# A change to a kernel

A Trainium2 kernel in Tile for eight cores. Each change is traced through the code before it is run; then its result is given, and at the end why.

## The inputs

From the reference program:

~~~python
kernel_name = 'mk_adaln_d1_jaxref_r8_f70f1d'
~~~

The reference program's inputs, by name, type and shape, before any split over the cores:

~~~text
L0_attn_q: bfloat16 [16, 256, 128]
L0_attn_Wq: bfloat16 [128, 128]
L0_attn_bq: bfloat16 [128]
L0_attn_Wk: bfloat16 [128, 128]
L0_attn_bk: bfloat16 [128]
L0_attn_Wv: bfloat16 [128, 128]
L0_attn_bv: bfloat16 [128]
L0_attn_Wo: bfloat16 [128, 128]
L0_attn_bo: bfloat16 [128]
L0_attn_rel_table: bfloat16 [129, 8]
L0_ffn_rw1: bfloat16 [128, 512]
L0_ffn_rb1: bfloat16 [512]
L0_ffn_rw2: bfloat16 [512, 8]
L0_ffn_rb2: bfloat16 [8]
L0_ffn_w1: bfloat16 [8, 128, 512]
L0_ffn_b1: bfloat16 [8, 512]
L0_ffn_w2: bfloat16 [8, 512, 128]
L0_ffn_b2: bfloat16 [8, 128]
L0_c: bfloat16 [16, 128]
L0_wmod: bfloat16 [128, 768]
~~~

## The kernel

This version passes the check below.

~~~python
import numpy as np
import ml_dtypes
import concourse.bass as bass
from concourse import mybir
AF = mybir.ActivationFunctionType
OP = mybir.AluOpType
F32 = mybir.dt.float32
BF = mybir.dt.bfloat16
CORES = ("core_a", "core_b", "hbm")
EPS = 1e-5
def input_shard_spec():
    return {"L0_attn_q": (CORES, None, None), "L0_c": (CORES, None)}
def _consts():
    p = np.arange(128)
    ident = np.eye(128, dtype=np.float32)
    maskq = (p[:, None] // 8 == np.arange(16)[None, :]).astype(np.float32)
    maskb = np.repeat(maskq, 32, axis=1)
    expand = np.zeros((128, 16, 8, 4), np.float32)
    for h in range(16):
        for d in range(8):
            expand[h * 8 + d, h, d, :] = 1.0
    maskr = (3 - (p[:, None] % 4) == np.arange(4)[None, :]).astype(np.float32)
    allc = np.concatenate([ident, expand.reshape(128, 512), maskr, maskb], axis=1)
    return allc.astype(ml_dtypes.bfloat16)
def kernel(tc, ins, outs):
    nc = tc.nc
    x, c = ins["L0_attn_q"], ins["L0_c"]
    cb_np = _consts()
    NCB = cb_np.shape[1]
    cb_d = nc.inline_tensor(cb_np, name="const_bf")
    sync, act, pool, dve, pe = nc.sync, nc.scalar, nc.gpsimd, nc.vector, nc.tensor
    ISQ = float(1.0 / np.sqrt(8.0))
    with tc.sbuf_pool(name="sb", bufs=1) as sb, tc.sbuf_pool(name="wk", bufs=2) as wk, \
            tc.psum_pool(name="psS", bufs=3) as psS, tc.psum_pool(name="psM", bufs=2) as psM, \
            tc.tile_pool(name="dr", bufs=1, space=bass.MemoryType.DRAM) as dr:
        def S_(name):
            return psS.tile([128, 1024], F32, name=name, tag="S")
        def M_(name, dt=F32, cols=512):
            return psM.tile([128, cols], dt, name=name, tag="M")
        def T_(name, shape, dt=F32):
            return sb.tile(shape, dt, name=name)
        act.preload_act_table_set("natural_log_exp_and_others")
        xt = T_("xt", [128, 2, 2, 128], BF)
        sync.dma_start(out=xt[:], in_=x[:, :, :].rearrange("b (p t) e -> p b t e", t=2))
        cT_in = T_("cT_in", [128, 2], BF)
        bqkv = T_("bqkv", [128, 3], BF)
        relT = T_("relT", [8, 129], BF)
        cb = T_("cb", [128, NCB], BF)
        wmod = T_("wmod", [128, 768], BF)
        wq, wkk, wv, wo = (T_(n, [128, 128], BF) for n in ("wq", "wkk", "wv", "wo"))
        with nc.allow_non_contiguous_dma(reason="small transposed tables"):
            act.dma_start(out=relT[:], in_=ins["L0_attn_rel_table"][:, :].rearrange("r d -> d r"))
            act.dma_start(out=cT_in[:], in_=c[:, :].rearrange("b e -> e b"))
            sync.dma_start(out=wmod[:], in_=ins["L0_wmod"][:, :])
            act.dma_start(out=cb[:], in_=cb_d[:, :])
            for i, n in enumerate(("bq", "bk", "bv")):
                sync.dma_start(out=bqkv[:, i:i + 1], in_=ins["L0_attn_" + n][:].rearrange("(e o) -> e o", o=1))
        for t, n in ((wq, "Wq"), (wkk, "Wk"), (wv, "Wv"), (wo, "Wo")):
            sync.dma_start(out=t[:], in_=ins["L0_attn_" + n][:, :])
        bo_row = T_("bo_row", [1, 128], BF)
        sync.dma_start(out=bo_row[:], in_=ins["L0_attn_bo"][:].rearrange("(o e) -> o e", o=1))
        b1x = T_("b1x", [128, 9, 128], BF)
        for cc in range(4):
            sync.dma_start(out=b1x[32 * cc:32 * cc + 1, 0:8, :],
                           in_=ins["L0_ffn_b1"][:, 128 * cc:128 * cc + 128].rearrange("(o k) f -> o k f", o=1))
            sync.dma_start(out=b1x[32 * cc:32 * cc + 1, 8, :],
                           in_=ins["L0_ffn_rb1"][128 * cc:128 * cc + 128].rearrange("(o f) -> o f", o=1))
        b2 = T_("b2", [8, 128], BF)
        sync.dma_start(out=b2[:], in_=ins["L0_ffn_b2"][:, :])
        rb2 = T_("rb2", [1, 8], BF)
        sync.dma_start(out=rb2[:], in_=ins["L0_ffn_rb2"][:].rearrange("(o e) -> o e", o=1))
        rw1 = T_("rw1", [128, 512], BF)
        sync.dma_start(out=rw1[:], in_=ins["L0_ffn_rw1"][:, :])
        rw2 = T_("rw2", [128, 4, 8], BF)
        sync.dma_start(out=rw2[:], in_=ins["L0_ffn_rw2"][:, :].rearrange("(c p) e -> p c e", p=128))
        w1 = T_("w1", [128, 8, 512], BF)
        w2 = T_("w2", [128, 8, 4, 128], BF)
        for e in range(0, 8, 2):
            sync.dma_start(out=w1[:, e:e + 2, :], in_=ins["L0_ffn_w1"][e:e + 2, :, :].rearrange("k e f -> e k f"))
            sync.dma_start(out=w2[:, e:e + 2], in_=ins["L0_ffn_w2"][e:e + 2, :, :].rearrange("k (c p) f -> p k c f", p=128))
        ident = cb[:, 0:128]
        expand = cb[:, 128:640].rearrange("p (h r) -> p h r", h=16)
        maskr = cb[:, 640:644]
        maskb = cb[:, 644:1156].rearrange("p (h n) -> p h n", h=16)
        epsT = T_("epsT", [128, 1])
        dve.memset(epsT[:], EPS)
        ones = T_("ones", [128, 512], BF)
        pool.memset(ones[:], 1.0)
        vA = T_("vA", [128, 4, 16, 9], BF)
        pool.memset(vA[:], 1.0)
        zz = T_("zz", [8, 192], BF)
        pool.memset(zz[:], 0.0)
        rext = T_("rext", [8, 512], BF)
        relF = T_("relF", [8, 2])
        act.activation(relF[:, 0:1], relT[:, 0:1], AF.Copy)
        act.activation(relF[:, 1:2], relT[:, 128:129], AF.Copy)
        act.activation(rext[:, 191:320], relT[:, :], AF.Copy)
        act.activation(rext[:, 0:191], zz[:, 0:191], AF.Identity, bias=relF[:, 0:1])
        act.activation(rext[:, 320:512], zz[:], AF.Identity, bias=relF[:, 1:2])
        rext_d = dr.tile([8, 512], BF, name="rext_d")
        act.dma_start(out=rext_d[:], in_=rext[:])
        MW = 496
        Mt = T_("Mt", [128, MW], BF)
        src = rext_d[:]
        for g in range(4):
            sk = bass.AP(tensor=src.tensor, offset=src.offset + 4 * g, ap=[[512, 8], [1, 4], [1, MW]])
            (act if g % 2 else sync).dma_start(out=Mt[32 * g:32 * g + 32, :], in_=sk)
        def ln_stats(src, n, name):
            st = T_(name + "_st", [128, n, 6])
            mv = T_(name + "_mv", [128, n, 2])
            for t in range(n):
                dve.bn_stats(st[:, t], src[:, t])
            for t in range(n):
                dve.bn_aggr(mv[:, t], st[:, t])
            rs = T_(name + "_rs", [128, n])
            act.activation(rs[:], mv[:, :, 1], AF.Ln, bias=epsT[:])
            act.activation(rs[:], rs[:], AF.Exp, scale=-0.5)
            return mv, rs
        xf = xt[:].rearrange("p b t e -> p (b t) e")
        mv1, rs1 = ln_stats(xf, 4, "ln1")
        xn = T_("xn", [128, 4, 128], BF)
        for t in range(4):
            dve.tensor_scalar(xn[:, t], xf[:, t], mv1[:, t, 0:1], rs1[:, t:t + 1], op0=OP.subtract, op1=OP.mult)
        sg = T_("sg", [128, 2])
        act.activation(sg[:], cT_in[:], AF.Exp, scale=-1.0)
        dve.tensor_scalar(sg[:], sg[:], 1.0, None, op0=OP.add)
        dve.reciprocal(sg[:], sg[:])
        sc = T_("sc", [128, 2], BF)
        dve.tensor_tensor(sc[:], sg[:], cT_in[:], op=OP.mult)
        pm = M_("pm")
        for i, k in enumerate((0, 1, 3, 4)):
            pe.matmul(pm[:, 2 * i:2 * i + 2], lhsT=wmod[:, 128 * k:128 * k + 128], rhs=sc[:], start=True, stop=True)
        modc = T_("modc", [128, 4, 2])
        dve.tensor_copy(modc[:], pm[:, 0:8].rearrange("p (k b) -> p k b", k=4))
        dve.tensor_scalar(modc[:, 1::2], modc[:, 1::2], 1.0, None, op0=OP.add)
        bqF = T_("bqF", [128, 3])
        dve.tensor_copy(bqF[:], bqkv[:])
        bkc = T_("bkc", [128, 1])
        dve.tensor_scalar(bkc[:], bqF[:, 1:2], ISQ, None, op0=OP.mult)
        pT = M_("pT", BF, 1024)
        for t in range(4):
            pe.transpose(pT[:, t * 128:(t + 1) * 128], xn[:, t], ident)
        hT = T_("hT", [128, 512], BF)
        for b in range(2):
            dve.tensor_scalar(hT[:, 256 * b:256 * b + 256].rearrange("e (p t) -> e t p", t=2),
                              pT[:, 256 * b:256 * b + 256].rearrange("e (t p) -> e t p", t=2),
                              modc[:, 1, b:b + 1], modc[:, 0, b:b + 1], op0=OP.mult, op1=OP.add)
        pq = M_("pq")
        pe.matmul(pq[:], lhsT=wq[:], rhs=hT[:], start=True, stop=True)
        qT = T_("qT", [128, 4, 4, 32], BF)
        pqv = pq[:].rearrange("p (k a q c) -> p k q a c", k=4, a=8, q=4)
        for g in range(4):
            o, i_ = qT[:, :, g].rearrange("p k (a c) -> p k a c", c=4), pqv[:, :, 3 - g]
            if g % 2 == 0:
                dve.tensor_scalar(o, i_, bqF[:, 0:1], None, op0=OP.add)
            else:
                act.activation(o, i_, AF.Identity, bias=bqF[:, 0:1])
        pk = M_("pk")
        pe.matmul(pk[:], lhsT=wkk[:], rhs=hT[:], start=True, stop=True)
        kT = T_("kT", [128, 512], BF)
        act.activation(kT[:], pk[:], AF.Identity, bias=bkc[:], scale=ISQ)
        qB = T_("qB", [128, 4, 4, 16, 32], BF)
        def mask_q(k):
            dve.tensor_tensor(qB[:, k], qT[:, k].unsqueeze(2).to_broadcast([128, 4, 16, 32]),
                              maskb.unsqueeze(1).to_broadcast([128, 4, 16, 32]), op=OP.mult)
        qR = T_("qR", [128, 16, 32, 4], BF)
        mask_q(0)
        for hh in range(2):
            pr = S_("pr")
            for h8 in range(8):
                for g in range(4):
                    pe.matmul(pr[32 * g:32 * g + 32, h8 * 128:(h8 + 1) * 128], lhsT=expand[:, hh * 8 + h8, :],
                              rhs=qT[:, :, g], start=True, stop=True, tile_position=(0, 32 * g))
            for j in range(2):
                dve.tensor_tensor(
                    qR[:, hh * 8 + 4 * j:hh * 8 + 4 * j + 4].rearrange("p h n c -> p (h n) c"),
                    pr[:, 512 * j:512 * j + 512].rearrange("p (n c) -> p n c", c=4),
                    maskr.unsqueeze(1).to_broadcast([128, 128, 4]), op=OP.mult)
        pvv = M_("pvv")
        for i in range(4):
            pe.matmul(pvv[:, i * 128:(i + 1) * 128], lhsT=hT[:, i * 128:(i + 1) * 128], rhs=wv[:], start=True, stop=True)
        dve.tensor_copy(vA[:, :, :, 0:8], pvv[:].rearrange("p (i h d) -> p i h d", i=4, h=16))
        for k in range(1, 4):
            mask_q(k)
        cT = T_("cT", [128, 512], BF)
        eTs = {}
        def unit(k, jh, gp):
            b, ah = k // 2, k % 2
            if (jh, gp) == (0, 0):
                eTs[k] = wk.tile([128, 2, 16, 4, 32], BF, name="eT")
            sp = S_("sp")
            for j in range(2):
                pe.matmul(sp[:, 512 * j:512 * j + 512], lhsT=kT[:, b * 256 + jh * 128:b * 256 + jh * 128 + 128],
                          rhs=qB[:, k, gp * 2 + j].rearrange("p h n -> p (h n)"), start=True, stop=False)
            for a in range(8):
                t0 = jh * 128 - 16 * (8 * ah + a) + 240
                for j in range(2):
                    g = gp * 2 + j
                    ov = sp[:, 512 * j:512 * j + 512].rearrange("p (h a c) -> p h a c", h=16, a=8)
                    pe.matmul(ov[:, :, a, :], lhsT=Mt[32 * g:32 * g + 32, t0:t0 + 128],
                              rhs=qR[32 * g:32 * g + 32, :, k * 8 + a, :],
                              start=False, stop=(a == 7), tile_position=(32 * g, 0))
            act.activation(eTs[k][:, jh, :, 2 * gp:2 * gp + 2, :].rearrange("p h g n -> p g h n"),
                           sp[:].rearrange("p (g h n) -> p g h n", g=2, h=16), AF.Exp)
        def context(k):
            b, eT = k // 2, eTs[k]
            pc = M_("pc")
            for h in range(16):
                for jh in range(2):
                    pe.matmul(pc[:, 9 * h:9 * h + 9], lhsT=eT[:, jh, h].rearrange("p g n -> p (g n)"),
                              rhs=vA[:, 2 * b + jh, h, :], start=(jh == 0), stop=(jh == 1))
            pcv = pc[:, 0:144].rearrange("p (h k) -> p h k", k=9)
            rc = wk.tile([128, 16], F32, name="rc")
            dve.reciprocal(rc[:], pcv[:, :, 8])
            cn = wk.tile([128, 16, 8], BF, name="cn")
            dve.tensor_tensor(cn[:], pcv[:, :, 0:8], rc[:].unsqueeze(2).to_broadcast([128, 16, 8]), op=OP.mult)
            pct = M_("pct", BF, 1024)
            pe.transpose(pct[:, 0:128], cn[:].rearrange("p h d -> p (h d)"), ident)
            cTv = cT[:, k * 128:k * 128 + 128].rearrange("p (a q c) -> p q a c", a=8, q=4)
            pcs = pct[:, 0:128].rearrange("p (g a c) -> p g a c", g=4, a=8)
            for g in range(4):
                dve.tensor_scalar(cTv[:, 3 - g], pcs[:, g], bqF[:, 2:3], None, op0=OP.add)
        gate = T_("gate", [128, 2, 2, 128])
        wog = T_("wog", [128, 2, 128], BF)
        bog = T_("bog", [1, 2, 128], BF)
        rgb = T_("rgb", [128, 2, 128])
        def gates():
            scr = T_("scr", [128, 2, 128], BF)
            pool.tensor_copy(scr[:], sc[:].unsqueeze(2).to_broadcast([128, 2, 128]))
            pg = M_("pg")
            for b in range(2):
                for i, k in enumerate((2, 5)):
                    pe.matmul(pg[:, (i * 2 + b) * 128:(i * 2 + b + 1) * 128], lhsT=scr[:, b, :],
                              rhs=wmod[:, 128 * k:128 * k + 128], start=True, stop=True)
            graw, gs, gneg = T_("graw", [128, 512]), T_("gs", [128, 512]), T_("gneg", [128, 512])
            dve.tensor_copy(graw[:], pg[:])
            dve.tensor_scalar(gs[:], graw[:], 0.0, 2.0, op0=OP.is_ge, op1=OP.mult)
            dve.tensor_scalar(gs[:], gs[:], -1.0, None, op0=OP.add)
            dve.tensor_scalar(gneg[:], graw[:], -1.0, 0.25, op0=OP.mult, op1=OP.max)
            pool.tensor_tensor(gneg[:], gneg[:], graw[:], op=OP.max) if False else \
                dve.tensor_tensor(gneg[:], gneg[:], graw[:], op=OP.max)
            pool.tensor_tensor(gate[:].rearrange("p a b e -> p (a b e)"), gs[:], gneg[:], op=OP.mult)
            for b in range(2):
                pool.tensor_tensor(wog[:, b], wo[:], gate[:, 0, b], op=OP.mult)
                pool.tensor_tensor(bog[:, b], bo_row[:], gate[0:1, 0, b], op=OP.mult)
            dve.reciprocal(rgb[:, 0], gate[:, 1, 0])
            dve.reciprocal(rgb[:, 1], gate[:, 1, 1])
        x1 = T_("x1", [128, 4, 128])
        h2 = T_("h2", [128, 512], BF)
        rs2 = {}
        def middle(b):
            pa = M_("pa")
            for t in range(2):
                o = pa[:, t * 128:(t + 1) * 128]
                pe.matmul(o, lhsT=cT[:, 256 * b:256 * b + 256].rearrange("p (n t) -> p t n", t=2)[:, t],
                          rhs=wog[:, b], start=True, stop=False)
                pe.matmul(o, lhsT=ones[0:1, 0:128], rhs=bog[:, b], start=False, stop=True)
            x1b = x1[:, 2 * b:2 * b + 2]
            dve.tensor_tensor(x1b, pa[:, 0:256].rearrange("p (t e) -> p t e", t=2), xt[:, b], op=OP.add)
            mv, rs = ln_stats(x1b, 2, "ln2_%d" % b)
            rs2[b] = rs
            x2 = T_("x2_%d" % b, [128, 2, 128], BF)
            for t in range(2):
                dve.tensor_scalar(x2[:, t], x1b[:, t], mv[:, t, 0:1], rs[:, t:t + 1], op0=OP.subtract, op1=OP.mult)
            pT2 = M_("pT2", BF, 1024)
            for t in range(2):
                pe.transpose(pT2[:, t * 128:(t + 1) * 128], x2[:, t], ident)
            dve.tensor_scalar(h2[:, 256 * b:256 * b + 256], pT2[:, 0:256],
                              modc[:, 3, b:b + 1], modc[:, 2, b:b + 1], op0=OP.mult, op1=OP.add)
        units = [(jh, gp) for jh in range(2) for gp in range(2)]
        for k in range(4):
            for i, (jh, gp) in enumerate(units):
                unit(k, jh, gp)
                if i == 1 and k > 0:
                    context(k - 1)
                    if k == 2:
                        middle(0)
            if k == 0:
                gates()
        context(3)
        middle(1)
        warm = T_("warm", [128, 1])
        act.activation(warm[:], rs2[1][:, 0:1], AF.Silu)
        def hidden(wsrc, e):
            sh = wk.tile([128, 4, 512], BF, name="sh", tag="sh")
            phs = [S_("ph"), S_("ph")]
            for cc in range(4):
                o = phs[cc // 2][:, 512 * (cc % 2):512 * (cc % 2) + 512]
                pe.matmul(o, lhsT=b1x[32 * cc:32 * cc + 1, e, :], rhs=ones[32 * cc:32 * cc + 1, :], start=True, stop=False,
                          tile_position=(32 * cc, 0))
            for cc in range(4):
                o = phs[cc // 2][:, 512 * (cc % 2):512 * (cc % 2) + 512]
                pe.matmul(o, lhsT=wsrc[:, 128 * cc:128 * cc + 128], rhs=h2[:], start=False, stop=True)
            for c2 in range(2):
                act.activation(sh[:, 2 * c2:2 * c2 + 2].rearrange("p c n -> p (c n)"), phs[c2][:], AF.Silu)
            return sh
        we = T_("we", [128, 4, 8])
        acc = T_("acc", [128, 4, 128])
        def router(sr):
            pl = M_("pl")
            for t in range(4):
                for cc in range(4):
                    pe.matmul(pl[:, 8 * t:8 * t + 8], lhsT=sr[:, cc, 128 * t:128 * t + 128], rhs=rw2[:, cc, :],
                              start=(cc == 0), stop=False)
                pe.matmul(pl[:, 8 * t:8 * t + 8], lhsT=ones[0:1, 0:128], rhs=rb2[:], start=False, stop=True)
            lg, mx = T_("lg", [128, 4, 8]), T_("mx", [128, 4, 8])
            dve.tensor_copy(lg[:].rearrange("p t e -> p (t e)"), pl[:, 0:32])
            for t in range(4):
                dve.max(mx[:, t], lg[:, t])
            dd, p1, p2, w_b = (T_(n, [128, 4, k]) for n, k in (("dd", 1), ("p1", 1), ("p2", 1), ("w_b", 8)))
            dve.tensor_tensor(dd[:], mx[:, :, 1:2], mx[:, :, 0:1], op=OP.subtract)
            act.activation(p2[:], dd[:], AF.Tanh, scale=0.5)
            dve.tensor_scalar(p1[:], p2[:], -0.5, 0.5, op0=OP.mult, op1=OP.add)
            dve.tensor_scalar(p2[:], p2[:], 0.5, 0.5, op0=OP.mult, op1=OP.add)
            dve.tensor_tensor(we[:], lg[:], mx[:, :, 0:1].to_broadcast([128, 4, 8]), op=OP.is_ge)
            dve.tensor_tensor(w_b[:], lg[:], mx[:, :, 1:2].to_broadcast([128, 4, 8]), op=OP.is_ge)
            dve.tensor_tensor(w_b[:], w_b[:], we[:], op=OP.subtract)
            dve.tensor_tensor(we[:], we[:], p1[:].to_broadcast([128, 4, 8]), op=OP.mult)
            dve.tensor_tensor(w_b[:], w_b[:], p2[:].to_broadcast([128, 4, 8]), op=OP.mult)
            dve.tensor_tensor(we[:], we[:], w_b[:], op=OP.add)
            web = T_("web", [128, 4, 8], BF)
            dve.tensor_copy(web[:], we[:])
            pw = M_("pw", BF, 1024)
            for t in range(4):
                pe.transpose(pw[0:8, 128 * t:128 * t + 128], web[:, t], ident)
            weT = T_("weT", [8, 512], BF)
            dve.tensor_copy(weT[:], pw[0:8, 0:512])
            pB = M_("pB")
            for t in range(4):
                pe.matmul(pB[:, 128 * t:128 * t + 128], lhsT=weT[:, 128 * t:128 * t + 128], rhs=b2[:], start=True, stop=True)
            for b in range(2):
                pool.tensor_tensor(acc[:, 2 * b:2 * b + 2], x1[:, 2 * b:2 * b + 2],
                                   rgb[:, b].unsqueeze(1).to_broadcast([128, 2, 128]), op=OP.mult)
            dve.tensor_tensor(acc[:].rearrange("p t e -> p (t e)"), acc[:].rearrange("p t e -> p (t e)"), pB[:], op=OP.add)
        mine = T_("mine", [128, 4, 128], BF)
        def second(sh, e):
            py = M_("py")
            for t in range(4):
                for cc in range(4):
                    pe.matmul(py[:, 128 * t:128 * t + 128], lhsT=sh[:, cc, 128 * t:128 * t + 128],
                              rhs=w2[:, e, cc], start=(cc == 0), stop=(cc == 3))
            for t in range(4):
                dve.scalar_tensor_tensor(acc[:, t], py[:, 128 * t:128 * t + 128], we[:, t, e:e + 1], acc[:, t],
                                         op0=OP.mult, op1=OP.add)
                if e == 7 and t % 2 == 1:
                    b = t // 2
                    dve.tensor_tensor(mine[:, 2 * b:2 * b + 2], acc[:, 2 * b:2 * b + 2],
                                      gate[:, 1, b].unsqueeze(1).to_broadcast([128, 2, 128]), op=OP.mult)
        sr = hidden(rw1[:], 8)
        prev = hidden(w1[:, 0], 0)
        router(sr)
        for e in range(1, 8):
            cur = hidden(w1[:, e], e)
            second(prev, e - 1)
            prev = cur
        second(prev, 7)
        every = T_("every", [128, 8, 512], BF)
        with tc.collective(replica_groups=[list(range(8))], shared_outs=[every[:]], sems=1) as cc_:
            (recv,) = cc_.sems
            inc = cc_.remote_dma_broadcast_einops(every[:], mine[:].rearrange("p t e -> p (t e)"), remote_sem=recv,
                                                  repeat="R p f -> S p R f")
            cc_.wait_inc(recv, inc, acquire=[every[:]])
        for b in range(2):
            sync.dma_start(out=outs[0][:, :, :].rearrange("(r b) (p t) e -> b p r (t e)", b=2, t=2)[b],
                           in_=every[:, :, 256 * b:256 * b + 256])
~~~

## The check

Each version is built for the chip and then run in the instruction-level simulator with its race detector on. The run must end, and the outputs must be finite and agree with the reference within bounds. A version can fail by a data race, a semaphore race, a deadlock, NaN or inf, wrong values, a read of memory that it has not written, or a refusal by the build. The simulator fills memory that was never written with NaN and refuses most reads of bytes that still belong to an earlier tile. Tile gives a tile its slot at its first write; tiles of one tag take their slots in the order in which the code first writes them, while other ready work may be reordered; a deadlock over slots is found when the kernel is built.

## Change 1, to the kernel above

~~~diff
--- before.py
+++ after.py
@@ -49,14 +49,28 @@
         wmod = T_("wmod", [128, 768], BF)
         wq, wkk, wv, wo = (T_(n, [128, 128], BF) for n in ("wq", "wkk", "wv", "wo"))
         with nc.allow_non_contiguous_dma(reason="small transposed tables"):
+            act.dma_start(out=cT_in[:], in_=c[:, :].rearrange("b e -> e b"))
             act.dma_start(out=relT[:], in_=ins["L0_attn_rel_table"][:, :].rearrange("r d -> d r"))
-            act.dma_start(out=cT_in[:], in_=c[:, :].rearrange("b e -> e b"))
             sync.dma_start(out=wmod[:], in_=ins["L0_wmod"][:, :])
             act.dma_start(out=cb[:], in_=cb_d[:, :])
+            sync.dma_start(out=wq[:], in_=ins["L0_attn_Wq"][:, :])
+            sync.dma_start(out=wkk[:], in_=ins["L0_attn_Wk"][:, :])
             for i, n in enumerate(("bq", "bk", "bv")):
                 sync.dma_start(out=bqkv[:, i:i + 1], in_=ins["L0_attn_" + n][:].rearrange("(e o) -> e o", o=1))
-        for t, n in ((wq, "Wq"), (wkk, "Wk"), (wv, "Wv"), (wo, "Wo")):
-            sync.dma_start(out=t[:], in_=ins["L0_attn_" + n][:, :])
+        sync.dma_start(out=wv[:], in_=ins["L0_attn_Wv"][:, :])
+        sync.dma_start(out=wo[:], in_=ins["L0_attn_Wo"][:, :])
+        rext = T_("rext", [8, 512], BF)
+        pool.tensor_copy(rext[:, 191:320], relT[:, :])
+        pool.tensor_copy(rext[:, 0:191], relT[:, 0:1].to_broadcast([8, 191]))
+        pool.tensor_copy(rext[:, 320:512], relT[:, 128:129].to_broadcast([8, 192]))
+        rext_d = dr.tile([8, 512], BF, name="rext_d")
+        sync.dma_start(out=rext_d[:], in_=rext[:])
+        MW = 496
+        Mt = T_("Mt", [128, MW], BF)
+        src = rext_d[:]
+        for g in range(4):
+            sk = bass.AP(tensor=src.tensor, offset=src.offset + 4 * g, ap=[[512, 8], [1, 4], [1, MW]])
+            sync.dma_start(out=Mt[32 * g:32 * g + 32, :], in_=sk)
         bo_row = T_("bo_row", [1, 128], BF)
         sync.dma_start(out=bo_row[:], in_=ins["L0_attn_bo"][:].rearrange("(o e) -> o e", o=1))
         b1x = T_("b1x", [128, 9, 128], BF)
@@ -88,45 +102,36 @@
         pool.memset(ones[:], 1.0)
         vA = T_("vA", [128, 4, 16, 9], BF)
         pool.memset(vA[:], 1.0)
-        zz = T_("zz", [8, 192], BF)
-        pool.memset(zz[:], 0.0)
-        rext = T_("rext", [8, 512], BF)
-        relF = T_("relF", [8, 2])
-        act.activation(relF[:, 0:1], relT[:, 0:1], AF.Copy)
-        act.activation(relF[:, 1:2], relT[:, 128:129], AF.Copy)
-        act.activation(rext[:, 191:320], relT[:, :], AF.Copy)
-        act.activation(rext[:, 0:191], zz[:, 0:191], AF.Identity, bias=relF[:, 0:1])
-        act.activation(rext[:, 320:512], zz[:], AF.Identity, bias=relF[:, 1:2])
-        rext_d = dr.tile([8, 512], BF, name="rext_d")
-        act.dma_start(out=rext_d[:], in_=rext[:])
-        MW = 496
-        Mt = T_("Mt", [128, MW], BF)
-        src = rext_d[:]
-        for g in range(4):
-            sk = bass.AP(tensor=src.tensor, offset=src.offset + 4 * g, ap=[[512, 8], [1, 4], [1, MW]])
-            (act if g % 2 else sync).dma_start(out=Mt[32 * g:32 * g + 32, :], in_=sk)
-        def ln_stats(src, n, name):
-            st = T_(name + "_st", [128, n, 6])
-            mv = T_(name + "_mv", [128, n, 2])
-            for t in range(n):
+        nhalf = T_("nhalf", [128, 2])
+        pool.memset(nhalf[:], -0.5)
+        def ln(src, name, on_pool):
+            st, mv, rs = T_(name + "_st", [128, 2, 6]), T_(name + "_mv", [128, 2, 2]), T_(name + "_rs", [128, 2])
+            for t in range(2):
                 dve.bn_stats(st[:, t], src[:, t])
-            for t in range(n):
+            for t in range(2):
                 dve.bn_aggr(mv[:, t], st[:, t])
-            rs = T_(name + "_rs", [128, n])
-            act.activation(rs[:], mv[:, :, 1], AF.Ln, bias=epsT[:])
-            act.activation(rs[:], rs[:], AF.Exp, scale=-0.5)
-            return mv, rs
-        xf = xt[:].rearrange("p b t e -> p (b t) e")
-        mv1, rs1 = ln_stats(xf, 4, "ln1")
-        xn = T_("xn", [128, 4, 128], BF)
-        for t in range(4):
-            dve.tensor_scalar(xn[:, t], xf[:, t], mv1[:, t, 0:1], rs1[:, t:t + 1], op0=OP.subtract, op1=OP.mult)
+            if on_pool:
+                dve.tensor_scalar(rs[:], mv[:, :, 1], EPS, None, op0=OP.add)
+                pool.tensor_tensor(rs[:], rs[:], nhalf[:], op=OP.pow)
+            else:
+                act.activation(rs[:], mv[:, :, 1], AF.Ln, bias=epsT[:])
+                act.activation(rs[:], rs[:], AF.Exp, scale=-0.5)
+            xn = T_(name + "_xn", [128, 2, 128], BF)
+            for t in range(2):
+                dve.tensor_scalar(xn[:, t], src[:, t], mv[:, t, 0:1], rs[:, t:t + 1], op0=OP.subtract, op1=OP.mult)
+            return xn
+        def burn(n, lhsT, rhs, cols):
+            wm = S_("wm")
+            for i in range(n):
+                pe.matmul(wm[:, 0:cols], lhsT=lhsT, rhs=rhs, start=True, stop=True)
+        burn(5, xt[:, 0, 0], xt[:].rearrange("p b t e -> p (b t e)"), 512)
         sg = T_("sg", [128, 2])
         act.activation(sg[:], cT_in[:], AF.Exp, scale=-1.0)
         dve.tensor_scalar(sg[:], sg[:], 1.0, None, op0=OP.add)
         dve.reciprocal(sg[:], sg[:])
         sc = T_("sc", [128, 2], BF)
         dve.tensor_tensor(sc[:], sg[:], cT_in[:], op=OP.mult)
+        xn0 = ln(xt[:, 0], "ln1_0", False)
         pm = M_("pm")
         for i, k in enumerate((0, 1, 3, 4)):
             pe.matmul(pm[:, 2 * i:2 * i + 2], lhsT=wmod[:, 128 * k:128 * k + 128], rhs=sc[:], start=True, stop=True)
@@ -134,54 +139,71 @@
         dve.tensor_copy(modc[:], pm[:, 0:8].rearrange("p (k b) -> p k b", k=4))
         dve.tensor_scalar(modc[:, 1::2], modc[:, 1::2], 1.0, None, op0=OP.add)
         bqF = T_("bqF", [128, 3])
-        dve.tensor_copy(bqF[:], bqkv[:])
+        pool.tensor_copy(bqF[:], bqkv[:])
         bkc = T_("bkc", [128, 1])
-        dve.tensor_scalar(bkc[:], bqF[:, 1:2], ISQ, None, op0=OP.mult)
-        pT = M_("pT", BF, 1024)
-        for t in range(4):
-            pe.transpose(pT[:, t * 128:(t + 1) * 128], xn[:, t], ident)
+        pool.tensor_scalar(bkc[:], bqF[:, 1:2], ISQ, None, op0=OP.mult)
+        maskrF = T_("maskrF", [128, 4])
+        pool.tensor_copy(maskrF[:], maskr)
         hT = T_("hT", [128, 512], BF)
-        for b in range(2):
-            dve.tensor_scalar(hT[:, 256 * b:256 * b + 256].rearrange("e (p t) -> e t p", t=2),
-                              pT[:, 256 * b:256 * b + 256].rearrange("e (t p) -> e t p", t=2),
+        qT = T_("qT", [128, 4, 4, 32], BF)
+        kT = T_("kT", [128, 512], BF)
+        def project(b, xn, both):
+            pT = M_("pT", BF, 1024)
+            for t in range(2):
+                pe.transpose(pT[:, t * 128:(t + 1) * 128], xn[:, t], ident)
+            if both:
+                burn(2, xn[:, 0], ones[:], 512)
+            hb = hT[:, 256 * b:256 * b + 256]
+            dve.tensor_scalar(hb.rearrange("e (p t) -> e t p", t=2), pT[:, 0:256].rearrange("e (t p) -> e t p", t=2),
                               modc[:, 1, b:b + 1], modc[:, 0, b:b + 1], op0=OP.mult, op1=OP.add)
-        pq = M_("pq")
-        pe.matmul(pq[:], lhsT=wq[:], rhs=hT[:], start=True, stop=True)
-        qT = T_("qT", [128, 4, 4, 32], BF)
-        pqv = pq[:].rearrange("p (k a q c) -> p k q a c", k=4, a=8, q=4)
-        for g in range(4):
-            o, i_ = qT[:, :, g].rearrange("p k (a c) -> p k a c", c=4), pqv[:, :, 3 - g]
-            if g % 2 == 0:
-                dve.tensor_scalar(o, i_, bqF[:, 0:1], None, op0=OP.add)
+            pqk = M_("pqk")
+            pe.matmul(pqk[:, 0:256], lhsT=wq[:], rhs=hb, start=True, stop=True)
+            pe.matmul(pqk[:, 256:512], lhsT=wkk[:], rhs=hb, start=True, stop=True)
+            if both:
+                burn(4, wq[:], hb, 256)
+            pqv = pqk[:, 0:256].rearrange("p (k a q c) -> p k q a c", k=2, a=8, q=4)
+            for g in range(4):
+                o, i_ = qT[:, 2 * b:2 * b + 2, g].rearrange("p k (a c) -> p k a c", c=4), pqv[:, :, 3 - g]
+                if both and g % 2:
+                    act.activation(o, i_, AF.Identity, bias=bqF[:, 0:1])
+                else:
+                    dve.tensor_scalar(o, i_, bqF[:, 0:1], None, op0=OP.add)
+            if both:
+                act.activation(kT[:, 256 * b:256 * b + 256], pqk[:, 256:512], AF.Identity, bias=bkc[:], scale=ISQ)
             else:
-                act.activation(o, i_, AF.Identity, bias=bqF[:, 0:1])
-        pk = M_("pk")
-        pe.matmul(pk[:], lhsT=wkk[:], rhs=hT[:], start=True, stop=True)
-        kT = T_("kT", [128, 512], BF)
-        act.activation(kT[:], pk[:], AF.Identity, bias=bkc[:], scale=ISQ)
+                dve.tensor_scalar(kT[:, 256 * b:256 * b + 256], pqk[:, 256:512], ISQ, bkc[:], op0=OP.mult, op1=OP.add)
         qB = T_("qB", [128, 4, 4, 16, 32], BF)
-        def mask_q(k):
-            dve.tensor_tensor(qB[:, k], qT[:, k].unsqueeze(2).to_broadcast([128, 4, 16, 32]),
-                              maskb.unsqueeze(1).to_broadcast([128, 4, 16, 32]), op=OP.mult)
+        def mask_q(k, gp):
+            dve.tensor_tensor(qB[:, k, 2 * gp:2 * gp + 2], qT[:, k, 2 * gp:2 * gp + 2].unsqueeze(2).to_broadcast([128, 2, 16, 32]),
+                              maskb.unsqueeze(1).to_broadcast([128, 2, 16, 32]), op=OP.mult)
         qR = T_("qR", [128, 16, 32, 4], BF)
-        mask_q(0)
-        for hh in range(2):
+        def rel_q(b, both):
             pr = S_("pr")
-            for h8 in range(8):
+            for h in range(16):
                 for g in range(4):
-                    pe.matmul(pr[32 * g:32 * g + 32, h8 * 128:(h8 + 1) * 128], lhsT=expand[:, hh * 8 + h8, :],
-                              rhs=qT[:, :, g], start=True, stop=True, tile_position=(0, 32 * g))
-            for j in range(2):
-                dve.tensor_tensor(
-                    qR[:, hh * 8 + 4 * j:hh * 8 + 4 * j + 4].rearrange("p h n c -> p (h n) c"),
-                    pr[:, 512 * j:512 * j + 512].rearrange("p (n c) -> p n c", c=4),
-                    maskr.unsqueeze(1).to_broadcast([128, 128, 4]), op=OP.mult)
-        pvv = M_("pvv")
-        for i in range(4):
-            pe.matmul(pvv[:, i * 128:(i + 1) * 128], lhsT=hT[:, i * 128:(i + 1) * 128], rhs=wv[:], start=True, stop=True)
-        dve.tensor_copy(vA[:, :, :, 0:8], pvv[:].rearrange("p (i h d) -> p i h d", i=4, h=16))
-        for k in range(1, 4):
-            mask_q(k)
+                    pe.matmul(pr[32 * g:32 * g + 32, h * 64:h * 64 + 64], lhsT=expand[:, h, :],
+                              rhs=qT[:, 2 * b:2 * b + 2, g], start=True, stop=True, tile_position=(0, 32 * g))
+            if both:
+                burn(4, wq[:], qT[:, 0:2].rearrange("p k g n -> p (k g n)"), 256)
+            prv = pr[:].rearrange("p (h n c) -> p h n c", h=16, c=4)
+            qv = qR[:, :, 16 * b:16 * b + 16, :]
+            if both:
+                for c4 in range(4):
+                    act.activation(qv[:, 8:16, :, c4], prv[:, 8:16, :, c4], AF.Copy, scale=maskrF[:, c4:c4 + 1])
+            for i in range(1 if both else 2):
+                dve.tensor_tensor(qv[:, 8 * i:8 * i + 8], prv[:, 8 * i:8 * i + 8],
+                                  maskr.unsqueeze(1).unsqueeze(1).to_broadcast([128, 8, 16, 4]), op=OP.mult)
+        def values(b):
+            pvv = M_("pvv")
+            for i in range(2):
+                pe.matmul(pvv[:, i * 128:(i + 1) * 128], lhsT=hT[:, b * 256 + i * 128:b * 256 + (i + 1) * 128],
+                          rhs=wv[:], start=True, stop=True)
+            dve.tensor_copy(vA[:, 2 * b:2 * b + 2, :, 0:8], pvv[:, 0:256].rearrange("p (i h d) -> p i h d", i=2, h=16))
+        project(0, xn0, True)
+        rel_q(0, True)
+        mask_q(0, 0)
+        mask_q(0, 1)
+        values(0)
         cT = T_("cT", [128, 512], BF)
         eTs = {}
         def unit(k, jh, gp):
@@ -237,8 +259,7 @@
             dve.tensor_scalar(gs[:], graw[:], 0.0, 2.0, op0=OP.is_ge, op1=OP.mult)
             dve.tensor_scalar(gs[:], gs[:], -1.0, None, op0=OP.add)
             dve.tensor_scalar(gneg[:], graw[:], -1.0, 0.25, op0=OP.mult, op1=OP.max)
-            pool.tensor_tensor(gneg[:], gneg[:], graw[:], op=OP.max) if False else \
-                dve.tensor_tensor(gneg[:], gneg[:], graw[:], op=OP.max)
+            dve.tensor_tensor(gneg[:], gneg[:], graw[:], op=OP.max)
             pool.tensor_tensor(gate[:].rearrange("p a b e -> p (a b e)"), gs[:], gneg[:], op=OP.mult)
             for b in range(2):
                 pool.tensor_tensor(wog[:, b], wo[:], gate[:, 0, b], op=OP.mult)
@@ -257,109 +278,120 @@
                 pe.matmul(o, lhsT=ones[0:1, 0:128], rhs=bog[:, b], start=False, stop=True)
             x1b = x1[:, 2 * b:2 * b + 2]
             dve.tensor_tensor(x1b, pa[:, 0:256].rearrange("p (t e) -> p t e", t=2), xt[:, b], op=OP.add)
-            mv, rs = ln_stats(x1b, 2, "ln2_%d" % b)
-            rs2[b] = rs
-            x2 = T_("x2_%d" % b, [128, 2, 128], BF)
-            for t in range(2):
-                dve.tensor_scalar(x2[:, t], x1b[:, t], mv[:, t, 0:1], rs[:, t:t + 1], op0=OP.subtract, op1=OP.mult)
+            x2 = ln(x1b, "ln2_%d" % b, True)
+            rs2[b] = x2
             pT2 = M_("pT2", BF, 1024)
             for t in range(2):
                 pe.transpose(pT2[:, t * 128:(t + 1) * 128], x2[:, t], ident)
             dve.tensor_scalar(h2[:, 256 * b:256 * b + 256], pT2[:, 0:256],
                               modc[:, 3, b:b + 1], modc[:, 2, b:b + 1], op0=OP.mult, op1=OP.add)
         units = [(jh, gp) for jh in range(2) for gp in range(2)]
+        fill = {
+            (0, 0): lambda: (mask_q(1, 0), mask_q(1, 1)),
+            (0, 3): lambda: project(1, ln(xt[:, 1], "ln1_1", False), False),
+            (1, 1): lambda: (context(0), rel_q(1, False)),
+            (1, 2): lambda: (mask_q(2, 0), mask_q(2, 1), values(1)),
+            (1, 3): gates,
+            (2, 1): lambda: (context(1), mask_q(3, 0), mask_q(3, 1)),
+            (2, 2): lambda: middle(0),
+            (3, 1): lambda: context(2),
+        }
         for k in range(4):
             for i, (jh, gp) in enumerate(units):
                 unit(k, jh, gp)
-                if i == 1 and k > 0:
-                    context(k - 1)
-                    if k == 2:
-                        middle(0)
-            if k == 0:
-                gates()
+                if (k, i) in fill:
+                    fill[k, i]()
         context(3)
-        middle(1)
         warm = T_("warm", [128, 1])
-        act.activation(warm[:], rs2[1][:, 0:1], AF.Silu)
-        def hidden(wsrc, e):
-            sh = wk.tile([128, 4, 512], BF, name="sh", tag="sh")
-            phs = [S_("ph"), S_("ph")]
+        act.activation(warm[:], eTs[3][:, 1, 15, 3, 31:32], AF.Silu)
+        def hidden(wsrc, e, b):
+            sh = wk.tile([128, 4, 256], BF, name="sh", tag="sh", bufs=3)
+            ph = S_("ph")
+            hb = h2[:, 256 * b:256 * b + 256]
+            for cc in (0, 2, 1, 3):
+                pe.matmul(ph[:, 256 * cc:256 * cc + 256], lhsT=b1x[32 * cc:32 * cc + 1, e, :], rhs=ones[32 * cc:32 * cc + 1, 0:256],
+                          start=(cc % 2 == 0), stop=False, tile_position=(32 * cc, 0))
             for cc in range(4):
-                o = phs[cc // 2][:, 512 * (cc % 2):512 * (cc % 2) + 512]
-                pe.matmul(o, lhsT=b1x[32 * cc:32 * cc + 1, e, :], rhs=ones[32 * cc:32 * cc + 1, :], start=True, stop=False,
-                          tile_position=(32 * cc, 0))
-            for cc in range(4):
-                o = phs[cc // 2][:, 512 * (cc % 2):512 * (cc % 2) + 512]
-                pe.matmul(o, lhsT=wsrc[:, 128 * cc:128 * cc + 128], rhs=h2[:], start=False, stop=True)
-            for c2 in range(2):
-                act.activation(sh[:, 2 * c2:2 * c2 + 2].rearrange("p c n -> p (c n)"), phs[c2][:], AF.Silu)
+                pe.matmul(ph[:, 256 * cc:256 * cc + 256], lhsT=wsrc[:, 128 * cc:128 * cc + 128], rhs=hb,
+                          start=False, stop=(cc % 2 == 1))
+            act.activation(sh[:].rearrange("p c n -> p (c n)"), ph[:], AF.Silu)
             return sh
         we = T_("we", [128, 4, 8])
         acc = T_("acc", [128, 4, 128])
-        def router(sr):
+        def router(sr, b):
             pl = M_("pl")
-            for t in range(4):
+            for t in range(2):
                 for cc in range(4):
                     pe.matmul(pl[:, 8 * t:8 * t + 8], lhsT=sr[:, cc, 128 * t:128 * t + 128], rhs=rw2[:, cc, :],
                               start=(cc == 0), stop=False)
                 pe.matmul(pl[:, 8 * t:8 * t + 8], lhsT=ones[0:1, 0:128], rhs=rb2[:], start=False, stop=True)
-            lg, mx = T_("lg", [128, 4, 8]), T_("mx", [128, 4, 8])
-            dve.tensor_copy(lg[:].rearrange("p t e -> p (t e)"), pl[:, 0:32])
-            for t in range(4):
+            nm = "_%d" % b
+            lg, mx = T_("lg" + nm, [128, 2, 8]), T_("mx" + nm, [128, 2, 8])
+            dve.tensor_copy(lg[:].rearrange("p t e -> p (t e)"), pl[:, 0:16])
+            for t in range(2):
                 dve.max(mx[:, t], lg[:, t])
-            dd, p1, p2, w_b = (T_(n, [128, 4, k]) for n, k in (("dd", 1), ("p1", 1), ("p2", 1), ("w_b", 8)))
+            dd, p1, p2, w_b = (T_(n + nm, [128, 2, k]) for n, k in (("dd", 1), ("p1", 1), ("p2", 1), ("w_b", 8)))
+            web_ = we[:, 2 * b:2 * b + 2]
             dve.tensor_tensor(dd[:], mx[:, :, 1:2], mx[:, :, 0:1], op=OP.subtract)
             act.activation(p2[:], dd[:], AF.Tanh, scale=0.5)
+            dve.tensor_tensor(web_, lg[:], mx[:, :, 0:1].to_broadcast([128, 2, 8]), op=OP.is_ge)
+            dve.tensor_tensor(w_b[:], lg[:], mx[:, :, 1:2].to_broadcast([128, 2, 8]), op=OP.is_ge)
+            dve.tensor_tensor(w_b[:], w_b[:], web_, op=OP.subtract)
             dve.tensor_scalar(p1[:], p2[:], -0.5, 0.5, op0=OP.mult, op1=OP.add)
             dve.tensor_scalar(p2[:], p2[:], 0.5, 0.5, op0=OP.mult, op1=OP.add)
-            dve.tensor_tensor(we[:], lg[:], mx[:, :, 0:1].to_broadcast([128, 4, 8]), op=OP.is_ge)
-            dve.tensor_tensor(w_b[:], lg[:], mx[:, :, 1:2].to_broadcast([128, 4, 8]), op=OP.is_ge)
-            dve.tensor_tensor(w_b[:], w_b[:], we[:], op=OP.subtract)
-            dve.tensor_tensor(we[:], we[:], p1[:].to_broadcast([128, 4, 8]), op=OP.mult)
-            dve.tensor_tensor(w_b[:], w_b[:], p2[:].to_broadcast([128, 4, 8]), op=OP.mult)
-            dve.tensor_tensor(we[:], we[:], w_b[:], op=OP.add)
-            web = T_("web", [128, 4, 8], BF)
-            dve.tensor_copy(web[:], we[:])
+            dve.tensor_tensor(web_, web_, p1[:].to_broadcast([128, 2, 8]), op=OP.mult)
+            dve.tensor_tensor(w_b[:], w_b[:], p2[:].to_broadcast([128, 2, 8]), op=OP.mult)
+            dve.tensor_tensor(web_, web_, w_b[:], op=OP.add)
+            web = T_("web" + nm, [128, 2, 8], BF)
+            dve.tensor_copy(web[:], web_)
             pw = M_("pw", BF, 1024)
-            for t in range(4):
+            for t in range(2):
                 pe.transpose(pw[0:8, 128 * t:128 * t + 128], web[:, t], ident)
-            weT = T_("weT", [8, 512], BF)
-            dve.tensor_copy(weT[:], pw[0:8, 0:512])
+            weT = T_("weT" + nm, [8, 256], BF)
+            dve.tensor_copy(weT[:], pw[0:8, 0:256])
             pB = M_("pB")
-            for t in range(4):
+            for t in range(2):
                 pe.matmul(pB[:, 128 * t:128 * t + 128], lhsT=weT[:, 128 * t:128 * t + 128], rhs=b2[:], start=True, stop=True)
-            for b in range(2):
-                pool.tensor_tensor(acc[:, 2 * b:2 * b + 2], x1[:, 2 * b:2 * b + 2],
-                                   rgb[:, b].unsqueeze(1).to_broadcast([128, 2, 128]), op=OP.mult)
-            dve.tensor_tensor(acc[:].rearrange("p t e -> p (t e)"), acc[:].rearrange("p t e -> p (t e)"), pB[:], op=OP.add)
-        mine = T_("mine", [128, 4, 128], BF)
-        def second(sh, e):
+            ab = acc[:, 2 * b:2 * b + 2]
+            pool.tensor_tensor(ab, x1[:, 2 * b:2 * b + 2], rgb[:, b].unsqueeze(1).to_broadcast([128, 2, 128]), op=OP.mult)
+            dve.tensor_tensor(ab, ab, pB[:, 0:256].rearrange("p (t e) -> p t e", t=2), op=OP.add)
+        mine = [T_("mine%d" % b, [128, 2, 128], BF) for b in range(2)]
+        def second(sh, e, b):
             py = M_("py")
-            for t in range(4):
+            for t in range(2):
                 for cc in range(4):
                     pe.matmul(py[:, 128 * t:128 * t + 128], lhsT=sh[:, cc, 128 * t:128 * t + 128],
                               rhs=w2[:, e, cc], start=(cc == 0), stop=(cc == 3))
-            for t in range(4):
-                dve.scalar_tensor_tensor(acc[:, t], py[:, 128 * t:128 * t + 128], we[:, t, e:e + 1], acc[:, t],
+            for t in range(2):
+                T = 2 * b + t
+                dve.scalar_tensor_tensor(acc[:, T], py[:, 128 * t:128 * t + 128], we[:, T, e:e + 1], acc[:, T],
                                          op0=OP.mult, op1=OP.add)
-                if e == 7 and t % 2 == 1:
-                    b = t // 2
-                    dve.tensor_tensor(mine[:, 2 * b:2 * b + 2], acc[:, 2 * b:2 * b + 2],
-                                      gate[:, 1, b].unsqueeze(1).to_broadcast([128, 2, 128]), op=OP.mult)
-        sr = hidden(rw1[:], 8)
-        prev = hidden(w1[:, 0], 0)
-        router(sr)
-        for e in range(1, 8):
-            cur = hidden(w1[:, e], e)
-            second(prev, e - 1)
+            if e == 7:
+                dve.tensor_tensor(mine[b][:], acc[:, 2 * b:2 * b + 2],
+                                  gate[:, 1, b].unsqueeze(1).to_broadcast([128, 2, 128]), op=OP.mult)
+        def gather(b):
+            every = T_("every%d" % b, [128, 8, 256], BF)
+            with tc.collective(replica_groups=[list(range(8))], shared_outs=[every[:]], sems=1) as cc_:
+                (recv,) = cc_.sems
+                inc = cc_.remote_dma_broadcast_einops(every[:], mine[b][:].rearrange("p t e -> p (t e)"), remote_sem=recv,
+                                                      repeat="R p f -> S p R f")
+                cc_.wait_inc(recv, inc, acquire=[every[:]])
+            sync.dma_start(out=outs[0][:, :, :].rearrange("(r b) (p t) e -> b p r (t e)", b=2, t=2)[b], in_=every[:])
+        sr0 = hidden(rw1[:], 8, 0)
+        prev = (hidden(w1[:, 0], 0, 0), 0, 0)
+        router(sr0, 0)
+        middle(1)
+        items = [(e, 0) for e in range(1, 8)] + [("r", 1)] + [(e, 1) for e in range(8)]
+        sr1 = None
+        for e, b in items:
+            if e == "r":
+                sr1 = hidden(rw1[:], 8, 1)
+                continue
+            cur = (hidden(w1[:, e], e, b), e, b)
+            second(*prev)
+            if prev[1:] == (7, 0):
+                router(sr1, 1)
+                gather(0)
             prev = cur
-        second(prev, 7)
-        every = T_("every", [128, 8, 512], BF)
-        with tc.collective(replica_groups=[list(range(8))], shared_outs=[every[:]], sems=1) as cc_:
-            (recv,) = cc_.sems
-            inc = cc_.remote_dma_broadcast_einops(every[:], mine[:].rearrange("p t e -> p (t e)"), remote_sem=recv,
-                                                  repeat="R p f -> S p R f")
-            cc_.wait_inc(recv, inc, acquire=[every[:]])
-        for b in range(2):
-            sync.dma_start(out=outs[0][:, :, :].rearrange("(r b) (p t) e -> b p r (t e)", b=2, t=2)[b],
-                           in_=every[:, :, 256 * b:256 * b + 256])
+        second(*prev)
+        gather(1)
~~~

### Trace

**Step 1. The diff in order.**
- DMA hunk: reorders the loads and moves `rext`, `rext_d` and `Mt` earlier. `rext` is now filled by three `pool.tensor_copy`. `zz` and `relF` go.
- LN hunk: `ln_stats` becomes `ln(src, name, on_pool)` over 2 tiles, with `nhalf` and a Pool `pow`. `burn` writes tag S.
- PSUM tags M (1 bank, 2 bufs) and S (2 banks, 3 bufs).
- Gates hunk: the dead `if False` goes.
- Loop hunk: a `fill` table replaces the inline calls; `warm` reads `eTs[3]`.
- `hidden(wsrc, e, b)`: one S tile holds four 256-column pieces; `sh` has 3 bufs.
- `router`, `second` and `gather` work per half, with two collectives and separate `mine`/`every` tiles.

**Step 2. `rext` and `Mt`.** Writes cover columns 191..319, 0..190 and 320..511, so all 512 are written. `relT` arrives by `act.dma_start` ahead of them. The operands are SBUF on Pool, which is legal. Each `Mt` read spans at most offset 12 + 3 + 495 = 510 within a 512 row. Tile orders the `rext_d` store before the four loads through the DRAM tile. Closed.

**Step 3. LayerNorm and burns.** For `on_pool`, `rs` = var + EPS, then `pow` with `nhalf` (memset -0.5, [128, 2]) gives the reciprocal root. Each Pool core touches its own partitions, and every operand is SBUF fp32. The Trainium skill does not say whether Pool takes `pow`; nothing printed refuses it. `burn(5, xt[:, 0, 0], ...)` uses loaded bytes and 512 columns, one bank; its result has no reader. In `project`, `burn(2, xn[:, 0], ones[:], 512)` reads the LayerNorm result and memset data.

**Step 4. Projection and relative queries.** `pqk` columns 0..255 take q and 256..511 take k. The second `start=True` clears bits, not data, and the first group is complete by then. DVE and ACT both read this bank; Tile serializes two engines in one bank. In `rel_q`, `h*64` puts heads 0..7 in bank 0 and 8..15 in bank 1. With `both`, ACT reads bank 1 and DVE bank 0; without it, DVE covers both by `range(2)`. The 64 columns are (k, a, c), so n = k*8 + a, matching `qv = qR[:, :, 16 * b:16 * b + 16, :]`. Output slices are column tiles `(0, 32 * g)`, in different quadrants, which may share a bank. `maskrF` is [128, 4] fp32, and its column scales ACT by partition.

**Step 5. Is any half read before its fill?**
- First trip: `unit(0, 0, 0)` reads `kT` 0..127, `qB[:, 0]` and `qR` n 0..7, all written before the loop.
- Middle: `unit(1, ...)` has `mask_q(1, *)` from (0,0). `unit(2, 0, 0)` needs `project(1)` at (0,3), `rel_q(1)` at (1,1) and `mask_q(2, *)` at (1,2), all earlier.
- Last: `unit(3, ...)` has its mask from (2,1); `context(2)` at (3,1) has `values(1)` from (1,2).
- `eT` has 2 slots: tile 2 needs `context(0)`, at (1,1); tile 3 needs `context(1)`, at (2,1). `middle(0)` at (2,2) follows `gates` at (1,3).

No missing producer appears.

**Step 6. `sh` slots.** Order: sr0, e0..e7 of half 0 (tiles 1..8), sr1 (9), then (0,1) as 10. Tile 3 needs sr0, freed by `router(sr0, 0)`. Tile 9 needs tile 6 (e5), consumed when e6 was made. Tile 10 needs tile 7 (e6), consumed in trip (7,0). Tile 12 needs sr1, consumed by the router in trip (0,1). No cycle.

**Step 7. `hidden` flags.** Piece `cc` occupies columns 256*cc to 256*cc+255. A bank has 512 fp32, so cc 0 and 1 share bank 0, and 2 and 3 share bank 1. Issue order is 0, 2, 1, 3 with `start=(cc % 2 == 0)`. The cc 0 start clears bank 0's bits, so cc 1 with `start=False` overwrites; cc 3 behaves alike after cc 2. Later weight matmuls add to set bits. The arithmetic closes, given in-order writes.

**Step 8. `hidden` row tiles.** Do cc 0 and cc 1 meet in bank 0 while both run? The bias matmuls use `tile_position=(32 * cc, 0)`, so cc 0 is row tile 0 and cc 1 row tile 32, each writing 128 partitions by 256 columns of one bank. Formerly each cc had 512 columns, so each row tile owned a bank. The Trainium skill's TensorE page says matmuls on different row groups run concurrently, with starts about 4 ns apart. At 256 columns each lasts over 100 ns, so cc 2 in between (row tile 64, bank 1) does not hold cc 1 until cc 0 is done. The PSUM page says different row tiles may not access one bank at the same time, software must keep them apart, and hardware raises a collision at four or more columns. Tile gives two TensorE instructions queue order only. No wait or full-array matmul stands between cc 0 and cc 1. The same holds for cc 2 (row 64) and cc 3 (row 96) in bank 1. The conflict stays open.

**Step 9. Does `unit` show the same pattern?** There j = 0 and 1 take different row tiles and different banks, and repeats over `a` reuse one row tile per bank. So the pairing in step 8 is new.

**Step 10. Tail.** `router(sr1, 1)` initializes `acc[:, 2:4]` and `we[:, 2:4]` before `second` of (0,1), one trip later. `mine[0]` is written in `second` of (7,0) before `gather(0)`. The two collectives name separate outputs and request their own sem; their internals are not printed.

**Step 11. Weighing.** Coverage, slots, bits and shapes hold. The first fault is the bias matmuls of `hidden`: two row tiles write one bank with nothing between them, starting with `hidden(rw1[:], 8, 0)`. Data order alone would yield right sums, so a pass is possible if the detector treats TensorE queue order as sufficient. The forecast is a PSUM bank conflict.

Verdict before the run: it fails with a data race (chance of passing: 36 in 100).

### Result

The version failed with a data race.

~~~text
concourse.bass_interp.WorkerRaceCondition: Worker process crashed during simulation: 1 (exit code 1), 2 (exit code 1), 3 (exit code 1), 4 (exit code 1), 5 (exit code 1), 6 (exit code 1), 7 (exit code 1), 8 (exit code 1)
Worker 1 raised bass_rust.PsumBankConflict: PSUM bank conflict (core 0): PE WRITE(ph_978) and the earlier PE WRITE(ph_978) both use PSUM bank 0, partitions 0-31, and nothing orders them: the earlier instruction is PE instruction #1116 and engine PE is only synchronized with PE instructions through #1076. PSUM collision: two Tensor Engine matmuls from different row tiles (stationary operands at SBUF partitions 0 and 32, tiling mode 32x128) write the same PSUM bank quadrant (partitions 0-127 and 0-127) without ordering. The PE array runs different row tiles of one tiling mode concurrently; on tr [cut]
Prior Instruction I-979 :  PE Matmult out=[dt.float32@ph_978_set:[[1024, 128], [1, 256]]] in=[dt.bfloat16@ones_173_set:[[512, 1], [1, 256]], dt.bfloat16@b1x_144_set+1024:[[1152, 1], [1, 128]]] start_tensor_calc=True stop_tensor_calc=False tile_size=(32, 128) tile_position=(0, 0) ldweights=False  layer=timed_kernel
Current Instruction I-981 :  PE Matmult out=[dt.float32@ph_978_set+256:[[1024, 128], [1, 256]]] in=[dt.bfloat16@ones_173_set+16384:[[512, 1], [1, 256]], dt.bfloat16@b1x_144_set+37888:[[1152, 1], [1, 128]]] start_tensor_calc=False stop_tensor_calc=False tile_size=(32, 128) tile_position=(32, 0) ldweights=False  layer=timed_kernel
Prior Instruction Traceback:
File "kernel.py", line 380, in kernel
sr0 = hidden(rw1[:], 8, 0)
File "kernel.py", line 312, in hidden
pe.matmul(ph[:, 256 * cc:256 * cc + 256], lhsT=b1x[32 * cc:32 * cc + 1, e, :], rhs=ones[32 * cc:32 * cc + 1, 0:256],
~~~

## Trying a fix

Step 8 found this fault: I-979 is the cc 0 bias matmul at row tile 0, I-981 the cc 1 one at row tile 32, 256 columns on in bank 0. The repair gives each bank's two pieces one row tile, pieces 2 and 3 included.

~~~diff
--- before.py
+++ after.py
@@ -74,10 +74,10 @@
         bo_row = T_("bo_row", [1, 128], BF)
         sync.dma_start(out=bo_row[:], in_=ins["L0_attn_bo"][:].rearrange("(o e) -> o e", o=1))
-        b1x = T_("b1x", [128, 9, 128], BF)
-        for cc in range(4):
-            sync.dma_start(out=b1x[32 * cc:32 * cc + 1, 0:8, :],
-                           in_=ins["L0_ffn_b1"][:, 128 * cc:128 * cc + 128].rearrange("(o k) f -> o k f", o=1))
-            sync.dma_start(out=b1x[32 * cc:32 * cc + 1, 8, :],
-                           in_=ins["L0_ffn_rb1"][128 * cc:128 * cc + 128].rearrange("(o f) -> o f", o=1))
+        b1x = T_("b1x", [128, 9, 256], BF)
+        for c2 in range(2):
+            sync.dma_start(out=b1x[32 * c2:32 * c2 + 1, 0:8, :],
+                           in_=ins["L0_ffn_b1"][:, 256 * c2:256 * c2 + 256].rearrange("(o k) f -> o k f", o=1))
+            sync.dma_start(out=b1x[32 * c2:32 * c2 + 1, 8, :],
+                           in_=ins["L0_ffn_rb1"][256 * c2:256 * c2 + 256].rearrange("(o f) -> o f", o=1))
         b2 = T_("b2", [8, 128], BF)
         sync.dma_start(out=b2[:], in_=ins["L0_ffn_b2"][:, :])
@@ -310,6 +310,7 @@
             hb = h2[:, 256 * b:256 * b + 256]
             for cc in (0, 2, 1, 3):
-                pe.matmul(ph[:, 256 * cc:256 * cc + 256], lhsT=b1x[32 * cc:32 * cc + 1, e, :], rhs=ones[32 * cc:32 * cc + 1, 0:256],
-                          start=(cc % 2 == 0), stop=False, tile_position=(32 * cc, 0))
+                r = 32 * (cc // 2)
+                pe.matmul(ph[:, 256 * cc:256 * cc + 256], lhsT=b1x[r:r + 1, e, 128 * (cc % 2):128 * (cc % 2) + 128],
+                          rhs=ones[r:r + 1, 0:256], start=(cc % 2 == 0), stop=False, tile_position=(r, 0))
             for cc in range(4):
                 pe.matmul(ph[:, 256 * cc:256 * cc + 256], lhsT=wsrc[:, 128 * cc:128 * cc + 128], rhs=hb,
~~~

Bias pieces 0 and 1 now use row tile 0 and bank 0, pieces 2 and 3 row tile 32 and bank 1, so no two row tiles meet in a bank. The start flags and order stay right. `b1x` grows from 2304 to 4608 bytes per partition, which is small. The stopped run had not reached the per-half experts or the two collectives, so a hidden fault there remains the main risk. Chance of passing: 83 in 100.

The patched version passed the check.

The run confirms that the reported collision, in `ph`'s first bank, is gone in the simulator, as is the like pair in its second bank, which the code shows but the stopped run did not report, and that the per-half experts and both collectives pass behind them; it was not run on a chip. The patch cures the fault: the two pieces of a bank now share a row tile. It gives up the four-way spread of the bias matmuls, which now use two row tiles, and doubles `b1x`. The printed code shows no other place to mend.

## Why change 1 failed

The PSUM page gives the rule: different row tiles may not write one bank quadrant at the same time, and software has to keep them apart. Tile gives two TensorE writes queue order only, which is not enough there. The passing kernel gave each `cc` 512 columns, so each row tile had its own bank.

The PSUM page measured error 1004 for such pairs at four or more columns per matmul, so a chip can be expected to end such a run with that error; this kernel's pair is not shown running on a chip.

The trace in hindsight. The forecast was right, and for the right cause: step 8 decided it, with step 9 separating it from `unit`, and both hold. The result settles step 11's doubt whether TensorE queue order would satisfy the detector: it does not across row tiles of one tiling mode in one bank quadrant. The patched version keeps the Pool `pow`, so step 3's open point is settled for the build and the simulator, not for a chip. Step 10 left the collectives' internals aside; `wait_inc` holds this core's later reads and writes of the half's `every` tile, here the output DMA.

To carry over. When row-tiled matmuls get narrower outputs packed into one PSUM tile, recompute which bank each row tile writes: two row tiles of one tiling mode in one bank quadrant need an ordering that queue order does not give.
